# Macaron block: two ternary-weight feed-forward layers around a gated linear recurrence

A Trainium2 kernel in raw Bass, and a series of changes to it. Each change is traced through the code, then its result is given.

The kernel keeps all of `X` in SBUF, in groups of four 128-row tiles, and passes over the groups three times: a feed-forward layer, a gated recurrence and a second feed-forward layer, each added back into `X`. In a feed-forward step PE transposes the normalised rows into `T`, `up` fills `U01` and `U23`, ACT applies Gelu and splits the result with DVE into fp16 parts `h_hi` and `h_lo`, `gram` puts the row sums of squares on a masked diagonal in `G` (in the last step, in `T`), and `down` writes one bank of `Y` (in the last step, `U01`). DVE also takes the layer-norm statistics, runs the scan and adds results into `X`, while Pool computes roots and scales. Each engine runs its own program inside one block, and counting semaphores alone order them, including every reuse of a PSUM bank. Loads of `X` come from SP with one semaphore per group, and stores wait for the counts that mark the final additions.

## The inputs

The reference program's inputs, by name, type and shape:

~~~text
L0_attn_x: float32 [32, 256, 128]
L0_attn_Wf: float32 [128, 128]
L0_attn_Wi: float32 [128, 128]
L0_attn_Wh: float32 [128, 128]
L0_ffn_w_up: float32 [512, 128]
L0_ffn_w_down: float32 [128, 512]
~~~

## The kernel

This version passes the check below. Parts that the changes do not touch are left out, as marked.

~~~python
from contextlib import ExitStack
import concourse.bass as bass
from concourse import mybir
F32 = mybir.dt.float32
F16 = mybir.dt.float16
BF16 = mybir.dt.bfloat16
ALU = mybir.AluOpType
ACT = mybir.ActivationFunctionType
AXIS = mybir.AxisListType
P = 128
TILES = 4
GT = TILES * P
LN_EPS = 1e-5
RMS_EPS = 1e-8
H_SPLIT = 0.5
XN_SPLIT = 4096.0
POOL_TILES = 2
BY_ACT = 4
HALF = P // 2
OFF_DIAGONAL = -float(2 ** 60)
def build_macaron(nc, x_in, w_f, w_i, w_h, w_up, w_down, x_out):
    batch, seq, d = x_in.shape
    dff = w_up.shape[0]
    chunks = dff // P
    tiles = batch * seq // P
    groups = tiles // TILES
    assert d == P and chunks == 4 and GT % seq == 0 and groups % 2 == 0
    x_src = x_in.rearrange("b s d -> (b s) d").rearrange("(n p) d -> p n d", p=P)
    x_dst = x_out.rearrange("b s d -> (b s) d").rearrange("(n p) d -> p n d", p=P)
    with ExitStack() as ctx:
        def sb(name, shape, dt=F32):
            return ctx.enter_context(nc.sbuf_tensor(name, shape, dt))
        def sem(name):
            return ctx.enter_context(nc.semaphore(name))
        X = sb("X", [P, tiles, d])
# ... lines 36 to 40 left out
        minus_half = sb("minus_half", [P, TILES])
        up_raw = sb("up_raw", [P, chunks, d])
        down_raw = sb("down_raw", [P, dff])
        gate_raw = sb("gate_raw", [P, 3, d])
# ... lines 45 to 48 left out
        up_w = sb("up_w", [P, dff], F16)
        down_w = sb("down_w", [P, chunks, d], F16)
        down_w_half = sb("down_w_half", [P, chunks, d], F16)
        gate_w = sb("gate_w", [P, 3, d])
        st = sb("st", [P, 3, 2, TILES, 6])
        mv = [sb(f"mv{l}", [P, tiles, 4]) for l in range(3)]
        neg_mean = [sb(f"neg_mean{l}", [P, tiles]) for l in range(3)]
        shift = [None, sb("shift1", [P, tiles]), sb("shift2", [P, 2 * TILES])]
        rstd1 = sb("rstd1", [P, tiles])
        scale = [sb("scale0", [P, tiles, 2]), None, sb("scale2", [P, tiles, 2])]
        var_eps = sb("var_eps", [P, 2, TILES])
        root = [sb(f"root{l}", [P, 2, TILES, 4]) for l in range(3)]
# ... lines 61 to 63 left out
        xt_lo = sb("xt_lo", [P, 2, GT], F16)
        h_hi = sb("h_hi", [P, 2, chunks, GT], F16)
        h_lo = sb("h_lo", [P, 2, chunks, GT], F16)
        square_junk = sb("square_junk", [P, 2, TILES, P], BF16)
        ssq = sb("ssq", [P, 2, TILES])
# ... lines 69 to 77 left out
        T = ctx.enter_context(nc.psum_tensor("T", [P, GT], F32))
        G = ctx.enter_context(nc.psum_tensor("G", [P, TILES, P], F32))
        U01 = ctx.enter_context(nc.psum_tensor("U01", [P, 2, GT], F32))
        U23 = ctx.enter_context(nc.psum_tensor("U23", [P, 2, GT], F32))
        Y = ctx.enter_context(nc.psum_tensor("Y", [P, 2, TILES, d], F32))
        U = [U01, U23]
        Z = [[U01[:, 0, :], U01[:, 1, :], U23[:, 0, :]],
             [U23[:, 1, :], Y[:, 0].rearrange("p t d -> p (t d)"), Y[:, 1].rearrange("p t d -> p (t d)")]]
        O = G
        def z(g):
            if g == 1:
                return [Z[1][0], Z[0][0], Z[0][1]]
            return [Z[0][0], Z[1][1], Z[0][2]] if g == 2 else Z[g % 2]
        LAST = 2 * groups - 1
        scaled = cand[:, 0, :].rearrange("p (t d) -> p t d", d=d)
        def gram_of(F):
            return T[:].rearrange("p (t e) -> p t e", e=P) if F == LAST else G
        def down_tile(F, t):
            return U01[:, t // 2, t % 2 * d:(t % 2 + 1) * d] if F == LAST else Y[:, F % 2, t, :]
        total = [G[:, 0, 0:1], U23[:, 1, 0:1]]
        x_loaded = [sem(f"x_loaded{g}") for g in range(groups)]
        x_stored = sem("x_stored")
        w_up_loaded, w_down_loaded, w_gate_loaded = sem("w_up_loaded"), sem("w_down_loaded"), sem("w_gate_loaded")
        consts_set, ident_zero, floor_set = sem("consts_set"), sem("ident_zero"), sem("floor_set")
        wsum_done, wtotal_done, limit_done = sem("wsum_done"), sem("wtotal_done"), sem("limit_done")
        mask_done = sem("mask_done")
        signs_done, ternary_done = sem("signs_done"), sem("ternary_done")
        w_turned, gate_taken = sem("w_turned"), sem("gate_taken")
        var_first, den_first, xn_first = sem("var_first"), sem("den_first"), sem("xn_first")
        stats_done = [sem(f"stats_done{l}") for l in range(3)]
        mv_done = [sem(f"mv_done{l}") for l in range(3)]
        var_set = [sem(f"var_set{l}") for l in range(3)]
        root_done = [sem(f"root_done{l}") for l in range(3)]
        den_done = [sem(f"den_done{l}") for l in range(3)]
        rstd_done = [sem(f"rstd_done{l}") for l in range(3)]
        shift_done = [None, sem("shift_done1"), sem("shift_done2")]
        xn_act_ready = sem("xn_act_ready")
        xn_ready, xt_ready, xt_taken, hi_ready = sem("xn_ready"), sem("xt_ready"), sem("xt_taken"), sem("hi_ready")
        up_ready, gelu_done = sem("up_ready"), sem("gelu_done")
        h_hi_done, h_lo_done, w_halved = sem("h_hi_done"), sem("h_lo_done"), sem("w_halved")
        gram_done, ssq_done, rms_ready = sem("gram_done"), sem("ssq_done"), sem("rms_ready")
        rms_den_done, y_scale_done = sem("rms_den_done"), sem("y_scale_done")
        down_done, ffn_added, last_added = sem("down_done"), sem("ffn_added"), sem("last_added")
        scaled_done, pool_added, rows_added = sem("scaled_done"), sem("pool_added"), sem("rows_added")
        last_down = sem("last_down")
        gate_ready, sig_done, cand_done = sem("gate_ready"), sem("sig_done"), sem("cand_done")
        inject_done, scan_done = sem("inject_done"), sem("scan_done")
        turned_back, rnn_added = sem("turned_back"), sem("rnn_added")
        block = ctx.enter_context(nc.Block())
        def cols(g, n=TILES):
            return slice(g * TILES, g * TILES + n)
        def rides_with(F):
            l, k = (0, F) if F < groups else (2, F - groups)
            return (l, k + 5) if k + 5 < groups else None
        def rider(l, g):
            return None if g < 5 else g - 5 if l == 0 else g - 5 + groups
        alone = [F for F in range(2 * groups) if not rides_with(F)]
        def rstd(l, c):
            return rstd1[:, c:c + 1] if l == 1 else scale[l][:, c, 0:1]
        def y_factor(F, t):
            if not rides_with(F):
                return y_scale[:, F % 4, t:t + 1]
            l, g = rides_with(F)
            return scale[l][:, g * TILES + t, 1:2]
        def y_ready(engine, F):
            if rides_with(F):
                l, g = rides_with(F)
                engine.wait_ge(rstd_done[l], g + 1)
            else:
                engine.wait_ge(y_scale_done, alone.index(F) + 1)
        def by_both(n):
            return groups + 2 <= n <= 2 * groups
        def of_ffn(F):
            return F % groups
        def diagonal_by_max(F):
            return F >= 2 * groups - 4 or F == groups - 2
        def up_within_down(F):
            return 2 * groups - 4 <= F < LAST
        @block.sync
        def _(sp):
            for g in range(groups):
                sp.dma_start(X[:, cols(g), :], x_src[:, cols(g), :]).then_inc(x_loaded[g], 16)
                if g == 1:
                    sp.dma_start(up_raw[:], w_up.rearrange("(c p) d -> p c d", p=P)).then_inc(w_up_loaded, 16)
                    sp.dma_start(down_raw[:], w_down).then_inc(w_down_loaded, 16)
                    for n, w in enumerate((w_h, w_i, w_f)):
                        sp.dma_start(gate_raw[:, n, :], w).then_inc(w_gate_loaded, 16)
            for g in range(groups - 2):
                sp.wait_ge(ffn_added, groups + g + 1)
                sp.dma_start(x_dst[:, cols(g), :], X[:, cols(g), :]).then_inc(x_stored, 16)
            sp.wait_ge(last_added, 1)
            sp.dma_start(x_dst[:, tiles - 4:tiles - 2, :], X[:, tiles - 4:tiles - 2, :]).then_inc(x_stored, 16)
            sp.wait_ge(pool_added, 1)
            sp.dma_start(x_dst[:, tiles - 8:tiles - 6, :], X[:, tiles - 8:tiles - 6, :]).then_inc(x_stored, 16)
            sp.wait_ge(rows_added, 1)
            sp.dma_start(x_dst[:, tiles - 6:tiles - 4, :], X[:, tiles - 6:tiles - 4, :]).then_inc(x_stored, 16)
            sp.wait_ge(x_stored, 16 * (groups + 2))
        @block.gpsimd
        def _(pool):
# ... lines 177 to 184 left out
            def gram_constants():
                eng.memset(ident16[:], 0.0).then_inc(ident_zero, 1)
                eng.memset(off_diag[:], OFF_DIAGONAL).then_inc(ident_zero, 1)
                pool.wait_ge(ident_zero, 3)
                eng.affine_select(out=ident16[:], in_=ident16[:], compare_op=ALU.not_equal, fill=1.0, base=0,
                                  pattern=[[-1, P]], channel_multiplier=1).then_inc(consts_set, 1)
                for n in range(2):
                    eng.affine_select(out=off_diag[:], in_=off_diag[:], compare_op=ALU.not_equal, fill=0.0, base=-n * HALF,
                                      pattern=[[0, TILES], [-1, HALF]], channel_multiplier=1).then_inc(mask_done, 1)
                    pool.wait_ge(mask_done, n + 1)
            def ln_moments(l, g):
                pool.wait_ge(mv_done[l], g + 1)
                eng.tensor_scalar(mv[l][:, cols(g), 2], mv[l][:, cols(g), 1], RMS_EPS ** 2, LN_EPS * RMS_EPS ** 2,
                                  ALU.mult, ALU.add).then_inc(var_set[l], 1)
                eng.tensor_scalar(neg_mean[l][:, cols(g)], mv[l][:, cols(g), 0], -1.0, 1.0,
                                  ALU.mult, ALU.mult).then_inc(var_set[l], 1)
            def ln_roots(l, g):
                F = rider(l, g)
                w = 2 if F is None else 3
                pool.wait_ge(var_set[l], 2 * (g if l == 0 else g + 1))
                if F is not None:
                    pool.wait_ge(ssq_done, F + 1)
                eng.tensor_tensor(root[l][:, g % 2, :, 0:w], mv[l][:, cols(g), 1:1 + w], half[:, :, 0:w],
                                  ALU.pow).then_inc(root_done[l], 1)
                pool.wait_ge(root_done[l], g + 1)
                if F is None:
                    eng.tensor_tensor(den[l][:, g % 2, :, 0], root[l][:, g % 2, :, 0], root[l][:, g % 2, :, 1],
                                      ALU.add).then_inc(den_done[l], 1)
# ... lines 213 to 216 left out
            def first_roots():
                pool.wait_ge(var_first, 1)
                eng.tensor_tensor(root[0][:, 0, :, 0:2], mv[0][:, cols(0), 1:3], half[:, :, 0:2], ALU.pow).then_inc(root_done[0], 1)
            def rnn_scales(g):
                pool.wait_ge(var_set[1], 2 * (g + 1))
                eng.tensor_tensor(rstd1[:, cols(g)], var_eps[:, g % 2, :], minus_half[:],
                                  ALU.pow).then_inc(rstd_done[1], 1)
                pool.wait_ge(rstd_done[1], g + 1)
                eng.tensor_tensor(shift[1][:, cols(g)], neg_mean[1][:, cols(g)], rstd1[:, cols(g)],
                                  ALU.mult).then_inc(shift_done[1], 1)
# ... lines 227 to 236 left out
            def rms_step(F):
                par = F % 2
                pool.wait_ge(ssq_done, F + 1)
                eng.tensor_tensor(rms[:, par, :], ssq[:, par, :], half[:, :, 0], ALU.pow).then_inc(rms_ready, 1)
                pool.wait_ge(rms_ready, alone.index(F) + 1)
                eng.tensor_scalar(rms_den[:, F % 4, :], rms[:, par, :], 2.0 / dff ** 0.5, 2.0 * H_SPLIT * RMS_EPS,
                                  ALU.mult, ALU.add).then_inc(rms_den_done, 1)
            def inject_step(g):
                pool.wait_ge(cand_done, g + 1)
                pool.wait_ge(sig_done, 3 * g + 2)
                if g >= 2:
                    pool.wait_ge(scan_done, g - 1)
                eng.tensor_tensor(inject[:, g % 2, :], sig_i[:, g % 2, :], cand[:, g % 2, :], ALU.mult).then_inc(inject_done, 1)
# ... lines 250 to 311 left out
        def _(act):
            eng = nc.scalar
            act.preload_act_table(ACT.Gelu)
            def weight_magnitude(n):
                act.wait_ge(w_turned, n + 1)
                eng.activation(magnitude[:, n, :], Y[:, n].rearrange("p t d -> p (t d)"), ACT.Abs,
                               accum_out=abs_sum[:, n:n + 1]).then_inc(wsum_done, 1)
            def weight_signs(n):
                eng.activation(signs[:, n, :], Y[:, n].rearrange("p t d -> p (t d)"), ACT.Sign).then_inc(signs_done, 1)
            def high_part(F):
                n = F if F < groups else F + groups
                act.wait_ge(xt_ready, n + 1)
                if F >= 2:
                    act.wait_ge(up_ready, 2 * F - 2)
                eng.mul(xt_hi[:, F % 2, :], T[:], XN_SPLIT).then_inc(hi_ready, 1)
            def rnn_moments(g):
                act.wait_ge(mv_done[1], g + 1)
                if g >= 2:
                    act.wait_ge(rstd_done[1], g - 1)
                eng.activation(var_eps[:, g % 2, :], mv[1][:, cols(g), 1], ACT.Copy, bias=LN_EPS).then_inc(var_set[1], 1)
                eng.mul(neg_mean[1][:, cols(g)], mv[1][:, cols(g), 0], -1.0).then_inc(var_set[1], 1)
            def last_moments(g):
                act.wait_ge(mv_done[2], g + 1)
                eng.activation(mv[2][:, cols(g), 2], mv[2][:, cols(g), 1], ACT.Copy, bias=LN_EPS * RMS_EPS ** 2,
                               scale=RMS_EPS ** 2).then_inc(var_set[2], 1)
                eng.mul(neg_mean[2][:, cols(g)], mv[2][:, cols(g), 0], -1.0).then_inc(var_set[2], 1)
            def norm_tile(n, t):
                l, g = divmod(n, groups)
                act.wait_ge(shift_done[l], g + 1)
                act.wait_ge(xt_ready, n - 1)
                c = g * TILES + t
                eng.activation(xn[:, n % 2, t, :], X[:, c, :], ACT.Identity, bias=shift[l][:, c:c + 1],
                               scale=rstd(l, c)).then_inc(xn_act_ready, 1)
            def gelu(F, part):
                act.wait_ge(up_ready, 2 * F + part + 1)
                eng.activation(U[part][:], U[part][:], ACT.Gelu, scale=1.0 / XN_SPLIT).then_inc(gelu_done, 1)
            def h_high(F, part):
                act.wait_ge(gelu_done, 2 * F + part + 1)
                if F >= 2:
                    act.wait_ge(down_done, F - 1)
                eng.mul(h_hi[:, F % 2, 2 * part:2 * part + 2, :], U[part][:], H_SPLIT).then_inc(h_hi_done, 1)
            def scale_rows(F):
                y_ready(act, F)
                act.wait_ge(down_done, F + 1)
                for t in range(TILES):
                    m = eng.activation(scaled[:, t, :], down_tile(F, t), ACT.Identity, scale=y_factor(F, t))
                m.then_inc(scaled_done, 1)
            def gelu_chunk(c):
                if c == 0:
                    act.wait_ge(up_ready, 2 * LAST + 2)
                eng.activation(U[1][:, c, :], U[1][:, c, :], ACT.Gelu, scale=1.0 / XN_SPLIT).then_inc(gelu_done, 1)
            def h_high_chunk(c):
                act.wait_ge(gelu_done, 2 * LAST + 2 + c)
                eng.mul(h_hi[:, LAST % 2, 2 + c, :], U[1][:, c, :], H_SPLIT).then_inc(h_hi_done, 1)
            def copy_turned(g):
                act.wait_ge(xt_ready, groups + g + 1)
                if g >= 2:
                    act.wait_ge(gate_ready, 3 * (g - 1))
                eng.copy(xt[:, g % 2, :], T[:]).then_inc(xt_taken, 1)
            def gate(g, n):
                act.wait_ge(gate_ready, 3 * g + n + 1)
                if n == 1 and g >= 2:
                    act.wait_ge(inject_done, g - 1)
                out = (sig_h[:, g % 2, :], sig_i[:, g % 2, :], z(g)[2])[n]
                eng.activation(out, z(g)[n], ACT.Sigmoid).then_inc(sig_done, 1)
            def turned(n):
                if groups <= n < 2 * groups:
                    copy_turned(n - groups)
                elif n < 3 * groups:
                    high_part(n if n < groups else n - groups)
            def sum_squares(F):
                act.wait_ge(gram_done, F + 1)
                if not rides_with(F) and alone.index(F) >= 2:
                    act.wait_ge(rms_ready, alone.index(F) - 1)
                for t in range(TILES):
                    if rides_with(F):
                        l, g = rides_with(F)
                        m = eng.activation(square_junk[:, F % 2, t, 0:HALF], G[:, t, 0:HALF], ACT.Relu, scale=4.0 / dff,
                                           accum_out=mv[l][:, g * TILES + t, 3:4])
                    else:
                        m = eng.activation(square_junk[:, F % 2, t, 0:HALF], G[:, t, 0:HALF], ACT.Relu,
                                           accum_out=ssq[:, F % 2, t:t + 1])
                m.then_inc(ssq_done, 1)
# ... lines 395 to 463 left out
            for k in range(1, groups):
                ffn(groups + k, 2 * groups + k + 1)
            scale_rows(LAST - 1)
            act.wait_ge(last_added, 2)
            eng.dma_start(x_dst[:, tiles - 2:tiles, :], X[:, tiles - 2:tiles, :]).then_inc(x_stored, 16)
        @block.tensor
        def _(pe):
            def weight_total(n):
                pe.wait_ge(wsum_done, n + 1)
                pe.matmul(total[n], ones[:], abs_sum[:, n:n + 1], start=True, stop=True).then_inc(wtotal_done, 1)
            def turn_first():
                for t in range(TILES):
                    pe.wait_ge(xn_first, t + 1)
                    m = pe.transpose(T[:, t * P:(t + 1) * P], xn[:, 0, t, :], ident[:])
                m.then_inc(xt_ready, 1)
            def turn(n):
                pe.wait_ge(xn_ready, n)
                if by_both(n):
                    pe.wait_ge(xn_act_ready, 2 * (n - groups - 1))
                pe.wait_ge(xt_taken, n)
                for t in range(TILES):
                    m = pe.transpose(T[:, t * P:(t + 1) * P], xn[:, n % 2, t, :], ident[:])
                m.then_inc(xt_ready, 1)
            def up(F, part):
                n = F if F < groups else F + groups
                if part == 0:
                    pe.wait_ge(xt_taken, n + 1)
                if F == 0:
                    pe.wait_ge(ternary_done, 1)
                elif F == groups:
                    pe.wait_ge(sig_done, 3 * groups - 4 + 2 * part)
                    pe.wait_ge(cand_done, groups - 1 + part)
                    if part == 1:
                        pe.wait_ge(scan_done, groups - 1)
                else:
                    pe.wait_ge(h_lo_done, 2 * F + part - 1)
                for c in range(2):
                    f0 = (2 * part + c) * P
                    pe.matmul(U[part][:, c, :], up_w[:, f0:f0 + P], xt_hi[:, F % 2, :], start=True, stop=False)
                    m = pe.matmul(U[part][:, c, :], up_w[:, f0:f0 + P], xt_lo[:, F % 2, :], start=False, stop=True)
                m.then_inc(up_ready, 1)
            def gram(F, part=None):
                pe.wait_ge(h_lo_done, 2 * F + (1 if part == 0 else 2))
                if part != 1:
                    gram_free(F)
                    mask(F)
                for t in range(TILES):
                    for c in range(chunks) if part is None else (2 * part, 2 * part + 1):
                        m = products(F, t, c, t == TILES - 1 and c == chunks - 1)
                if part != 0:
                    m.then_inc(gram_done, 1)
            def gram_free(F):
                if F == 0:
                    pe.wait_ge(consts_set, 5)
                    pe.wait_ge(mask_done, 2)
                    pe.wait_ge(gate_taken, 1)
                elif F == groups:
                    pe.wait_ge(rnn_added, groups)
                if F >= 1:
                    pe.wait_ge(ssq_done, F)
            def mask(F):
                for n in range(2):
                    pe.matmul(gram_of(F)[n * HALF:(n + 1) * HALF, :, 0:HALF], ident16[:, n * HALF:(n + 1) * HALF], off_diag[:],
                              start=True, stop=False, tile_position=(0, n * HALF))
            def products(F, t, c, last):
                for right in (h_hi, h_lo):
                    for n in range(2):
                        e = slice(t * P + n * HALF, t * P + (n + 1) * HALF)
                        m = pe.matmul(gram_of(F)[n * HALF:(n + 1) * HALF, t, 0:HALF], h_hi[:, F % 2, c, e], right[:, F % 2, c, e],
                                      start=False, stop=last and right is h_lo, tile_position=(0, n * HALF))
                return m
            def last_gram(c):
                pe.wait_ge(h_lo_done, 2 * LAST + max(c, 1))
                if c == 0:
                    mask(LAST)
                for t in range(TILES):
                    m = products(LAST, t, c, t == TILES - 1 and c == chunks - 1)
                if c == chunks - 1:
                    m.then_inc(gram_done, 1)
            def down(F, rows=range(TILES)):
                par = F % 2
                if F == 0:
                    pe.wait_ge(w_halved, 1)
                if 2 <= F < LAST and 0 in rows:
                    pe.wait_ge(ffn_added, F - 1)
                for t in rows:
                    for c in range(chunks):
                        for part, w in ((h_hi, down_w), (h_lo, down_w_half)):
                            m = pe.matmul(down_tile(F, t), part[:, par, c, t * P:(t + 1) * P], w[:, c, :],
                                          start=(c == 0 and part is h_hi), stop=(c == chunks - 1 and part is h_lo))
                    if F == LAST and t % 2 == 1:
                        m.then_inc(last_down, 1)
                if TILES - 1 in rows and F < LAST:
                    m.then_inc(down_done, 1)
            def gate(g, n):
                if n == 0:
                    pe.wait_ge(xt_taken, groups + g + 1)
                if g == 0:
                    pe.wait_ge(h_lo_done, 2 * groups - 1 if n < 2 else 2 * groups)
                elif g == 1:
                    if n == 0:
                        pe.wait_ge(h_lo_done, 2 * groups)
                    elif n == 1:
                        pe.wait_ge(cand_done, 1)
                    else:
                        pe.wait_ge(sig_done, 2)
                elif g == 2:
                    if n == 0:
                        pe.wait_ge(sig_done, 5)
                    elif n == 1:
                        pe.wait_ge(ffn_added, groups - 1)
                    else:
                        pe.wait_ge(scan_done, 1)
                elif g == 3:
                    if n == 0:
                        pe.wait_ge(cand_done, 2)
                    elif n == 1:
                        pe.wait_ge(sig_done, 8)
                    else:
                        pe.wait_ge(ffn_added, groups)
                elif n == 0:
                    pe.wait_ge(cand_done, g - 1)
                    pe.wait_ge(sig_done, 3 * (g - 1))
                    pe.wait_ge(scan_done, g - 1)
                pe.matmul(z(g)[n], gate_w[:, n, :], xt[:, g % 2, :], start=True, stop=True).then_inc(gate_ready, 1)
            def turn_back(g):
                pe.wait_ge(scan_done, g + 1)
                if g == 0:
                    pe.wait_ge(ssq_done, groups)
                else:
                    pe.wait_ge(rnn_added, g)
                for t in range(TILES):
                    m = pe.transpose(O[:, t, :], hidden[:, g % 2, t * P:(t + 1) * P], ident[:])
                m.then_inc(turned_back, 1)
            def keep_busy(out, n):
                for _ in range(n):
                    pe.matmul(out, ones[:], ones[:], start=True, stop=True)
            pe.wait_ge(consts_set, 4)
            keep_busy(U01[:, 0, 0:P], 13)
            pe.wait_ge(w_up_loaded, 16)
            for c in range(chunks):
                m = pe.transpose(Y[:, 0, c, :], up_raw[:, c, :], ident[:])
            m.then_inc(w_turned, 1)
            keep_busy(U01[:, 0, 0:P], 3)
            weight_total(0)
            turn_first()
            pe.wait_ge(w_down_loaded, 16)
            for c in range(chunks):
                m = pe.transpose(Y[:, 1, c, :], down_raw[:, c * P:(c + 1) * P], ident[:])
            m.then_inc(w_turned, 1)
            pe.wait_ge(w_gate_loaded, 48)
            pe.wait_ge(limit_done, 1)
            for n in range(3):
                m = pe.transpose(G[:, n, :], gate_raw[:, n, :], ident[:])
            m.then_inc(w_turned, 1)
            up(0, 0)
            weight_total(1)
            turn(1)
            pe.wait_ge(limit_done, 2)
            up(0, 1)
            keep_busy(Y[:, 0, 0, :], 7)
            for k in range(1, groups):
                up(k, 0)
                turn(k + 1)
                gram(k - 1, 0)
                up(k, 1)
                gram(k - 1, 1)
                down(k - 1)
            turn(groups + 1)
            for n in range(3):
                gate(0, n)
            gate(1, 0)
            turn(groups + 2)
            gate(1, 1)
            gate(1, 2)
            gram(groups - 1)
            down(groups - 1)
            turn_back(0)
            for r in range(2, groups - 1):
# ... lines 643 to 656 left out
            pe.wait_ge(sig_done, 3 * groups - 1)
            keep_busy(Y[:, 0, 0, :], 4)
            up(groups + 1, 0)
            turn_back(groups - 1)
            for k in range(1, groups):
                if k > 1 and not up_within_down(groups + k - 1):
                    up(groups + k, 0)
                if k + 1 < groups:
                    turn(2 * groups + k + 1)
                halves = 1 < k and not up_within_down(groups + k - 1)
                if halves:
                    gram(groups + k - 1, 0)
                up(groups + k, 1)
                gram(groups + k - 1, 1 if halves else None)
                if up_within_down(groups + k):
                    down(groups + k - 1, range(0, 2))
                    up(groups + k + 1, 0)
                    down(groups + k - 1, range(2, TILES))
                elif k < groups - 1:
                    down(groups + k - 1)
            down(LAST - 1, [0])
            last_gram(0)
            last_gram(1)
            last_gram(2)
            down(LAST - 1, [1])
            last_gram(3)
            down(LAST - 1, [2, 3])
            down(LAST)
        @block.vector
        def _(dve):
            vec = nc.vector
            def weight_limit(n):
                dve.wait_ge(wtotal_done, n + 1)
                vec.tensor_scalar(limit[:, n:n + 1], total[n], 0.5 / (dff * d), None, ALU.mult).then_inc(limit_done, 1)
            def ternary(n):
                dve.wait_ge(signs_done, n + 1)
                dve.wait_ge(limit_done, n + 1)
                out = down_w[:].rearrange("p c d -> p (c d)") if n else up_w[:]
                vec.scalar_tensor_tensor(out=out, in0=magnitude[:, n, :], scalar=limit[:, n:n + 1], in1=signs[:, n, :],
                                         op0=ALU.is_gt, op1=ALU.mult).then_inc(ternary_done, 1)
            def stats(l, g, part=range(TILES)):
                dve.wait_ge(x_loaded[g], 16)
                for t in part:
                    m = vec.bn_stats(st[:, l, g % 2, t, :], X[:, g * TILES + t, :])
                if TILES - 1 in part:
                    m.then_inc(stats_done[l], 1)
            def mean_var(l, g):
                dve.wait_ge(stats_done[l], g + 1)
                for t in range(TILES):
                    m = vec.bn_aggr(mv[l][:, g * TILES + t, 0:2], st[:, l, g % 2, t, :])
                m.then_inc(mv_done[l], 1)
            def scales(l, g):
                dve.wait_ge(den_done[l], g if l == 0 else g + 1)
                if rider(l, g) is None:
                    vec.reciprocal(scale[l][:, cols(g), 0], den[l][:, g % 2, :, 0]).then_inc(rstd_done[l], 1)
                else:
                    vec.reciprocal(scale[l][:, cols(g), :], den[l][:, g % 2]).then_inc(rstd_done[l], 1)
            def shift_last(g):
                dve.wait_ge(rstd_done[2], g + 1)
                vec.tensor_tensor(shift[2][:, cols(g)], neg_mean[2][:, cols(g)], scale[2][:, cols(g), 0],
                                  ALU.mult).then_inc(shift_done[2], 1)
            def first_variances():
                dve.wait_ge(mv_done[0], 1)
                vec.tensor_scalar(mv[0][:, cols(0), 2], mv[0][:, cols(0), 1], RMS_EPS ** 2, LN_EPS * RMS_EPS ** 2,
                                  ALU.mult, ALU.add).then_inc(var_first, 1)
            def early_moments(g):
                dve.wait_ge(mv_done[0], g + 1)
                vec.tensor_scalar(mv[0][:, cols(g), 2], mv[0][:, cols(g), 1], RMS_EPS ** 2, LN_EPS * RMS_EPS ** 2,
                                  ALU.mult, ALU.add).then_inc(var_set[0], 1)
                vec.tensor_scalar(neg_mean[0][:, cols(g)], mv[0][:, cols(g), 0], -1.0, None, ALU.mult).then_inc(var_set[0], 1)
            def first_norm():
                dve.wait_ge(root_done[0], 1)
# ... lines 729 to 736 left out
            def low_part(F):
                dve.wait_ge(hi_ready, F + 1)
                vec.scalar_tensor_tensor(out=xt_lo[:, F % 2, :], in0=T[:], scalar=XN_SPLIT, in1=xt_hi[:, F % 2, :],
                                         op0=ALU.mult, op1=ALU.subtract).then_inc(xt_taken, 1)
            def h_low(F, part):
                dve.wait_ge(h_hi_done, 2 * F + part + 1)
                vec.scalar_tensor_tensor(out=h_lo[:, F % 2, 2 * part:2 * part + 2, :], in0=h_hi[:, F % 2, 2 * part:2 * part + 2, :],
                                         scalar=-1.0 / H_SPLIT, in1=U[part][:], op0=ALU.mult, op1=ALU.add).then_inc(h_lo_done, 1)
            def halve_down():
                dve.wait_ge(ternary_done, 2)
                vec.tensor_scalar(down_w_half[:], down_w[:], H_SPLIT, None, ALU.mult).then_inc(w_halved, 1)
            def h_low_chunk(c):
                dve.wait_ge(h_hi_done, 2 * LAST + 2 + c)
                vec.scalar_tensor_tensor(out=h_lo[:, LAST % 2, 2 + c, :], in0=h_hi[:, LAST % 2, 2 + c, :],
                                         scalar=-1.0 / H_SPLIT, in1=U[1][:, c, :], op0=ALU.mult, op1=ALU.add).then_inc(h_lo_done, 1)
            def sum_squares(F):
                dve.wait_ge(gram_done, F + 1)
                dve.wait_ge(rms_ready, alone.index(F) - 1)
                vec.tensor_reduce(ssq[:, F % 2, :], gram_of(F)[:, :, 0:HALF], AXIS.X, ALU.max).then_inc(ssq_done, 1)
            def scale_y(F):
                dve.wait_ge(rms_den_done, alone.index(F) + 1)
                vec.reciprocal(y_scale[:, F % 4, :], rms_den[:, F % 4, :]).then_inc(y_scale_done, 1)
            def add_ffn(F):
                y_ready(dve, F)
                if F < LAST:
                    dve.wait_ge(down_done, F + 1)
                for t in range(TILES):
                    if F == LAST:
                        dve.wait_ge(last_down, t // 2 + 1)
                    xt_ = X[:, of_ffn(F) * TILES + t, :]
                    m = vec.scalar_tensor_tensor(out=xt_, in0=down_tile(F, t), scalar=y_factor(F, t), in1=xt_,
                                                 op0=ALU.mult, op1=ALU.add)
                    if F == LAST and t % 2 == 1:
                        m.then_inc(last_added, 1)
                if F < LAST:
                    m.then_inc(ffn_added, 1)
            def add_scaled_rows():
                dve.wait_ge(scaled_done, 1)
                vec.tensor_tensor(X[:, tiles - 6:tiles - 4, :], scaled[:, 2:4, :], X[:, tiles - 6:tiles - 4, :],
                                  ALU.add).then_inc(rows_added, 1)
            def candidate(g):
                dve.wait_ge(sig_done, 3 * g + 1)
                if g >= 2:
                    dve.wait_ge(inject_done, g - 1)
                vec.scalar_tensor_tensor(out=cand[:, g % 2, :], in0=z(g)[0], scalar=0.5, in1=sig_h[:, g % 2, :],
                                         op0=ALU.add, op1=ALU.max).then_inc(cand_done, 1)
# ... lines 783 to 789 left out
                    m = vec.tensor_tensor_scan(hidden[:, g % 2, part], z(g)[2][:, part], inject[:, g % 2, part],
                                               0.5, ALU.mult, ALU.add)
                m.then_inc(scan_done, 1)
            def add_rnn(g):
                dve.wait_ge(turned_back, g + 1)
                vec.tensor_tensor(X[:, cols(g), :], O[:], X[:, cols(g), :], ALU.add).then_inc(rnn_added, 1)
            later = [(l, g, t) for l in (1, 2) for g in range(groups) for t in range(TILES)]
            def later_stats(s):
                room = 0 if s < groups - 9 else 1 if s < groups - 5 else 5 if groups - 4 <= s < groups else 4
                for _ in range(min(room, len(later))):
                    l, g, t = later.pop(0)
                    if t == 0:
                        dve.wait_ge(ffn_added if l == 1 else rnn_added, g + 1)
                    m = vec.bn_stats(st[:, l, g % 2, t, :], X[:, g * TILES + t, :])
                    if t == TILES - 1:
                        m.then_inc(stats_done[l], 1)
                        mean_var(l, g)
            def finish_ffn(E):
                if not rides_with(E):
                    scale_y(E)
                if E == LAST - 2:
                    scale_y(E + 1)
                add_ffn(E)
            stats(0, 0)
            mean_var(0, 0)
            first_variances()
            stats(0, 1)
            mean_var(0, 1)
            early_moments(1)
# ... lines 819 to 822 left out
            low_part(0)
            stats(0, 2)
            mean_var(0, 2)
            early_moments(2)
            weight_limit(1)
            stats(0, 3)
            mean_var(0, 3)
            low_part(1)
# ... lines 831 to 834 left out
            halve_down()
            stats(0, 4)
            mean_var(0, 4)
            scales(0, 3)
            low_part(2)
            h_low(1, 0)
            stats(0, 5, range(3))
            h_low(1, 1)
            stats(0, 5, [3])
            mean_var(0, 5)
            scales(0, 4)
            stats(0, 6)
            mean_var(0, 6)
            for k in range(2, groups):
                if k + 1 < groups:
                    low_part(k + 1)
                h_low(k, 0)
                if 3 < k < groups - 3:
                    scales(0, k + 3)
                h_low(k, 1)
                if k <= 3:
                    scales(0, k + 3)
                if diagonal_by_max(k - 1):
                    sum_squares(k - 1)
                if k + 5 < groups:
                    stats(0, k + 5)
                    mean_var(0, k + 5)
                if k == groups - 1:
                    finish_ffn(k - 2)
                    candidate(0)
                    later_stats(k)
                else:
                    later_stats(k)
                    finish_ffn(k - 2)
            scan(0)
            candidate(1)
            finish_ffn(groups - 2)
            later_stats(groups + 1)
            scan(1)
            add_rnn(0)
            finish_ffn(groups - 1)
            candidate(2)
            later_stats(groups + 2)
            add_rnn(1)
            for s in range(groups + 3, 2 * groups - 2):
                r = s - groups
                scan(r - 1)
                candidate(r)
                later_stats(s)
                add_rnn(r - 1)
            scales(2, 0)
            shift_last(0)
            scan(groups - 3)
            candidate(groups - 2)
            later_stats(2 * groups - 2)
            scan(groups - 2)
            low_part(groups)
# ... lines 892 to 900 left out
            add_rnn(groups - 1)
            later_stats(2 * groups)
            scales(2, 3)
            for q in range(1, groups):
                s, F = 2 * groups + q, groups + q
                if q == 2:
                    scales(2, q + 2)
                if F < LAST:
                    low_part(F + 1)
                h_low(F, 0)
                if 2 < q < groups - 3:
                    scales(2, q + 3)
                if F < LAST:
                    h_low(F, 1)
                    if q == 2:
                        scales(2, q + 3)
                    if diagonal_by_max(F - 1):
                        sum_squares(F - 1)
                else:
                    h_low_chunk(0)
                    sum_squares(F - 1)
                    h_low_chunk(1)
                    sum_squares(F)
                later_stats(s)
                if q >= 2:
                    finish_ffn(F - 2)
            finish_ffn(LAST)
            add_scaled_rows()
def kernel(**inputs):
    import numpy as np
    import concourse.bacc as bacc
    from concourse.bass_utils import run_bass_kernel_spmd as run
    names = ["L0_attn_x", "L0_attn_Wf", "L0_attn_Wi", "L0_attn_Wh", "L0_ffn_w_up", "L0_ffn_w_down"]
    nc = bacc.Bacc("TRN2", target_bir_lowering=False, num_devices=1)
    arrays, args = {}, []
    for name in names:
        a = np.ascontiguousarray(inputs[name])
        arrays[f"in_{name}"] = a
        args.append(nc.dram_tensor(f"in_{name}", a.shape, mybir.dt.from_np(a.dtype), kind="ExternalInput").ap())
    out = nc.dram_tensor("out_x", arrays["in_L0_attn_x"].shape, F32, kind="ExternalOutput").ap()
    build_macaron(nc, *args, out)
    return run(nc, [arrays], core_ids=[0]).results[0]["out_x"]
~~~

## The check

Each version is built for the chip and then run in the instruction-level simulator with its race detector on. The run must end, and the outputs must be finite and agree with the reference within bounds. A version can fail by a data race (a PSUM bank conflict among them), a semaphore race, a deadlock, NaN or inf, wrong values, a read of memory that it has not written, or a refusal by the build. The simulator fills memory that was never written with NaN and refuses most reads of bytes that still belong to an earlier tile.

## Change 1, to the kernel above

~~~diff
--- before.py
+++ after.py
@@ -151,6 +151,8 @@
             return F % groups
         def diagonal_by_max(F):
             return F >= 2 * groups - 4 or F == groups - 2
+        def last_tile_late(F):
+            return 1 <= F < groups - 2 or groups < F < 2 * groups - 5
         def up_within_down(F):
             return 2 * groups - 4 <= F < LAST
         @block.sync
@@ -502,17 +504,8 @@
                     pe.matmul(U[part][:, c, :], up_w[:, f0:f0 + P], xt_hi[:, F % 2, :], start=True, stop=False)
                     m = pe.matmul(U[part][:, c, :], up_w[:, f0:f0 + P], xt_lo[:, F % 2, :], start=False, stop=True)
                 m.then_inc(up_ready, 1)
-            def gram(F, part=None):
-                pe.wait_ge(h_lo_done, 2 * F + (1 if part == 0 else 2))
-                if part != 1:
-                    gram_free(F)
-                    mask(F)
-                for t in range(TILES):
-                    for c in range(chunks) if part is None else (2 * part, 2 * part + 1):
-                        m = products(F, t, c, t == TILES - 1 and c == chunks - 1)
-                if part != 0:
-                    m.then_inc(gram_done, 1)
-            def gram_free(F):
+            def gram(F):
+                pe.wait_ge(h_lo_done, 2 * F + 2)
                 if F == 0:
                     pe.wait_ge(consts_set, 5)
                     pe.wait_ge(mask_done, 2)
@@ -521,6 +514,11 @@
                     pe.wait_ge(rnn_added, groups)
                 if F >= 1:
                     pe.wait_ge(ssq_done, F)
+                mask(F)
+                for t in range(TILES):
+                    for c in range(chunks):
+                        m = products(F, t, c, t == TILES - 1 and c == chunks - 1)
+                m.then_inc(gram_done, 1)
             def mask(F):
                 for n in range(2):
                     pe.matmul(gram_of(F)[n * HALF:(n + 1) * HALF, :, 0:HALF], ident16[:, n * HALF:(n + 1) * HALF], off_diag[:],
@@ -625,10 +623,11 @@
             for k in range(1, groups):
                 up(k, 0)
                 turn(k + 1)
-                gram(k - 1, 0)
+                if last_tile_late(k - 2):
+                    down(k - 2, [TILES - 1])
                 up(k, 1)
-                gram(k - 1, 1)
-                down(k - 1)
+                gram(k - 1)
+                down(k - 1, range(TILES - 1) if last_tile_late(k - 1) else range(TILES))
             turn(groups + 1)
             for n in range(3):
                 gate(0, n)
@@ -663,17 +662,16 @@
                     up(groups + k, 0)
                 if k + 1 < groups:
                     turn(2 * groups + k + 1)
-                halves = 1 < k and not up_within_down(groups + k - 1)
-                if halves:
-                    gram(groups + k - 1, 0)
+                if last_tile_late(groups + k - 2):
+                    down(groups + k - 2, [TILES - 1])
                 up(groups + k, 1)
-                gram(groups + k - 1, 1 if halves else None)
+                gram(groups + k - 1)
                 if up_within_down(groups + k):
                     down(groups + k - 1, range(0, 2))
                     up(groups + k + 1, 0)
                     down(groups + k - 1, range(2, TILES))
                 elif k < groups - 1:
-                    down(groups + k - 1)
+                    down(groups + k - 1, range(TILES - 1) if last_tile_late(groups + k - 1) else range(TILES))
             down(LAST - 1, [0])
             last_gram(0)
             last_gram(1)
@@ -756,11 +754,11 @@
             def scale_y(F):
                 dve.wait_ge(rms_den_done, alone.index(F) + 1)
                 vec.reciprocal(y_scale[:, F % 4, :], rms_den[:, F % 4, :]).then_inc(y_scale_done, 1)
-            def add_ffn(F):
+            def add_ffn(F, rows=range(TILES)):
                 y_ready(dve, F)
                 if F < LAST:
                     dve.wait_ge(down_done, F + 1)
-                for t in range(TILES):
+                for t in rows:
                     if F == LAST:
                         dve.wait_ge(last_down, t // 2 + 1)
                     xt_ = X[:, of_ffn(F) * TILES + t, :]
@@ -768,7 +766,7 @@
                                                  op0=ALU.mult, op1=ALU.add)
                     if F == LAST and t % 2 == 1:
                         m.then_inc(last_added, 1)
-                if F < LAST:
+                if F < LAST and TILES - 1 in rows:
                     m.then_inc(ffn_added, 1)
             def add_scaled_rows():
                 dve.wait_ge(scaled_done, 1)
@@ -804,7 +802,12 @@
                     if t == TILES - 1:
                         m.then_inc(stats_done[l], 1)
                         mean_var(l, g)
+            def in_halves(E):
+                return rides_with(E) and E % groups >= 2
             def finish_ffn(E):
+                if in_halves(E):
+                    add_ffn(E, range(2, TILES))
+                    return
                 if not rides_with(E):
                     scale_y(E)
                 if E == LAST - 2:
@@ -851,6 +854,8 @@
                 h_low(k, 0)
                 if 3 < k < groups - 3:
                     scales(0, k + 3)
+                if in_halves(k - 2):
+                    add_ffn(k - 2, range(2))
                 h_low(k, 1)
                 if k <= 3:
                     scales(0, k + 3)
@@ -910,6 +915,8 @@
                 h_low(F, 0)
                 if 2 < q < groups - 3:
                     scales(2, q + 3)
+                if in_halves(F - 2):
+                    add_ffn(F - 2, range(2))
                 if F < LAST:
                     h_low(F, 1)
                     if q == 2:
~~~

The change issues each gram whole, defers the last row tile of many `down` calls into the next loop turn, and splits some `add_ffn` calls into two halves. Two things are to be checked: whether `add_ffn(k - 2, range(2))` ahead of `h_low(k, 1)` waits only on work PE reaches without that `h_low`, and whether `h_high` overwrites `h_hi` only after the deferred `down` tile has read it.

In turn k DVE issues `h_low(k, 0)`, `scales(0, k + 3)`, then the first half. `rides_with(k - 2)` is `(0, k + 3)`, so `y_ready` wants the `rstd_done[0]` that this `scales` raises; behind it stands `ssq_done` k - 1, from `gram(k - 2)`, which needs `h_lo_done` 2k - 2. The half also waits for `down_done` k - 1. PE issues `down(k - 2, [TILES - 1])` after `up(k, 0)` and `turn(k + 1)`, ahead of `up(k, 1)`. `h_low(k, 0)` itself followed `h_high(k, 0)`, which waited for that same count. In the second sweep `scales(2, q + 3)` and `down(groups + k - 2, [TILES - 1])` stand likewise. No needed work lies behind `h_low(k, 1)`.

`h_high(F, part)` waits for `down_done` F - 1, and `down` raises it only when `TILES - 1 in rows`. The Trainium skill's page "TensorE: Matmul & The Clock Gate" has matmuls complete in program order, so that count ends every read of `h_hi[:, F % 2]` by `gram(F - 2)` and by all four tiles of `down(F - 2)`.

`ffn_added` likewise rises only with row 3, so `down(F)` reuses a fully read bank of `Y`.

Verdict: it passes the check.

Result: the version passed the check.

## Change 2, on top of change 1

~~~diff
--- before.py
+++ after.py
@@ -93,8 +93,9 @@
         def gram_of(F):
             return T[:].rearrange("p (t e) -> p t e", e=P) if F == LAST else G
         def down_tile(F, t):
-            return U01[:, t // 2, t % 2 * d:(t % 2 + 1) * d] if F == LAST else Y[:, F % 2, t, :]
+            return U[t // 2][:, t % 2, 0:d] if F == LAST else Y[:, F % 2, t, :]
         total = [G[:, 0, 0:1], U23[:, 1, 0:1]]
+        x_first = sem("x_first")
         x_loaded = [sem(f"x_loaded{g}") for g in range(groups)]
         x_stored = sem("x_stored")
         w_up_loaded, w_down_loaded, w_gate_loaded = sem("w_up_loaded"), sem("w_down_loaded"), sem("w_gate_loaded")
@@ -157,7 +158,9 @@
             return 2 * groups - 4 <= F < LAST
         @block.sync
         def _(sp):
-            for g in range(groups):
+            sp.dma_start(X[:, 0:2, :], x_src[:, 0:2, :]).then_inc(x_first, 16)
+            sp.dma_start(X[:, 2:TILES, :], x_src[:, 2:TILES, :]).then_inc(x_loaded[0], 16)
+            for g in range(1, groups):
                 sp.dma_start(X[:, cols(g), :], x_src[:, cols(g), :]).then_inc(x_loaded[g], 16)
                 if g == 1:
                     sp.dma_start(up_raw[:], w_up.rearrange("(c p) d -> p c d", p=P)).then_inc(w_up_loaded, 16)
@@ -549,7 +552,7 @@
                         for part, w in ((h_hi, down_w), (h_lo, down_w_half)):
                             m = pe.matmul(down_tile(F, t), part[:, par, c, t * P:(t + 1) * P], w[:, c, :],
                                           start=(c == 0 and part is h_hi), stop=(c == chunks - 1 and part is h_lo))
-                    if F == LAST and t % 2 == 1:
+                    if F == LAST:
                         m.then_inc(last_down, 1)
                 if TILES - 1 in rows and F < LAST:
                     m.then_inc(down_done, 1)
@@ -693,8 +696,11 @@
                 vec.scalar_tensor_tensor(out=out, in0=magnitude[:, n, :], scalar=limit[:, n:n + 1], in1=signs[:, n, :],
                                          op0=ALU.is_gt, op1=ALU.mult).then_inc(ternary_done, 1)
             def stats(l, g, part=range(TILES)):
-                dve.wait_ge(x_loaded[g], 16)
                 for t in part:
+                    if g == 0 and t == 0:
+                        dve.wait_ge(x_first, 16)
+                    elif t == part[0] or g == 0 and t == 2:
+                        dve.wait_ge(x_loaded[g], 16)
                     m = vec.bn_stats(st[:, l, g % 2, t, :], X[:, g * TILES + t, :])
                 if TILES - 1 in part:
                     m.then_inc(stats_done[l], 1)
@@ -760,7 +766,7 @@
                     dve.wait_ge(down_done, F + 1)
                 for t in rows:
                     if F == LAST:
-                        dve.wait_ge(last_down, t // 2 + 1)
+                        dve.wait_ge(last_down, t + 1)
                     xt_ = X[:, of_ffn(F) * TILES + t, :]
                     m = vec.scalar_tensor_tensor(out=xt_, in0=down_tile(F, t), scalar=y_factor(F, t), in1=xt_,
                                                  op0=ALU.mult, op1=ALU.add)
@@ -794,7 +800,9 @@
             later = [(l, g, t) for l in (1, 2) for g in range(groups) for t in range(TILES)]
             def later_stats(s):
                 room = 0 if s < groups - 9 else 1 if s < groups - 5 else 5 if groups - 4 <= s < groups else 4
-                for _ in range(min(room, len(later))):
+                later_tiles(room)
+            def later_tiles(n):
+                for _ in range(min(n, len(later))):
                     l, g, t = later.pop(0)
                     if t == 0:
                         dve.wait_ge(ffn_added if l == 1 else rnn_added, g + 1)
@@ -852,6 +860,8 @@
                 if k + 1 < groups:
                     low_part(k + 1)
                 h_low(k, 0)
+                if k == 2:
+                    stats(0, k + 5, range(3))
                 if 3 < k < groups - 3:
                     scales(0, k + 3)
                 if in_halves(k - 2):
@@ -861,9 +871,15 @@
                     scales(0, k + 3)
                 if diagonal_by_max(k - 1):
                     sum_squares(k - 1)
+                if k == 2:
+                    finish_ffn(k - 2)
+                    stats(0, k + 5, [3])
+                elif k + 5 < groups:
+                    stats(0, k + 5)
                 if k + 5 < groups:
-                    stats(0, k + 5)
                     mean_var(0, k + 5)
+                if k == 2:
+                    continue
                 if k == groups - 1:
                     finish_ffn(k - 2)
                     candidate(0)
@@ -913,6 +929,8 @@
                 if F < LAST:
                     low_part(F + 1)
                 h_low(F, 0)
+                if q == 2:
+                    later_tiles(3)
                 if 2 < q < groups - 3:
                     scales(2, q + 3)
                 if in_halves(F - 2):
@@ -928,9 +946,13 @@
                     sum_squares(F - 1)
                     h_low_chunk(1)
                     sum_squares(F)
-                later_stats(s)
-                if q >= 2:
+                if q == 2:
                     finish_ffn(F - 2)
+                    later_tiles(1)
+                else:
+                    later_stats(s)
+                    if q > 2:
+                        finish_ffn(F - 2)
             finish_ffn(LAST)
             add_scaled_rows()
 def kernel(**inputs):
~~~

The change spreads the last `down` over the four banks of `U01` and `U23`, signals it per tile, splits the first load of `X`, and reorders some statistics. Two things are to be checked: whether all reads of `U23` by `h_low_chunk` end before `down(LAST)` writes there, and whether every `bn_stats` on group 0 follows the DMA that fills its tile.

On PE `down(LAST)` follows `last_gram(3)`, which waits for `h_lo_done` at 2 * LAST + 3. Each earlier F gives two increments, `h_low(LAST, 0)` gives one, and `h_low_chunk(0)` and `h_low_chunk(1)` give the last two. The count therefore includes both reads of `U23` and the last read of `U01`; ACT's `h_high_chunk` precedes them through `h_hi_done`. The four tiles now lie in four banks. PE raises `last_down` once per tile and `add_ffn` waits for t + 1, so DVE reads a finished bank while PE writes the next.

`X[:, 0:2, :]` signals `x_first` and `X[:, 2:TILES, :]` signals `x_loaded[0]`, 16 on each. `stats(0, 0)` waits for the first before t = 0 and the second before t = 2, so tiles 1 and 3 are covered too. Partial calls on groups 5 and 7 wait at `t == part[0]`.

At k = 2 the moved `finish_ffn(0)` needs `rstd_done[0]` 6, from the `scales(0, 5)` just ahead of it, and `down(0)`, which PE issues in turn k = 1. Neither needs the statistics behind it.

Verdict: it passes the check.

Result: the version passed the check.

## Change 3, on top of change 1

~~~diff
--- before.py
+++ after.py
@@ -766,7 +766,7 @@
                                                  op0=ALU.mult, op1=ALU.add)
                     if F == LAST and t % 2 == 1:
                         m.then_inc(last_added, 1)
-                if F < LAST and TILES - 1 in rows:
+                if F < LAST:
                     m.then_inc(ffn_added, 1)
             def add_scaled_rows():
                 dve.wait_ge(scaled_done, 1)
~~~

The change makes `add_ffn` increment `ffn_added` at the end of every call with `F < LAST`, whichever rows the call covers. Two things are to be checked: whether the `ffn_added` count that `down(F)` awaits means all four tiles of `Y[:, F % 2]` have been read, and whether the count `sp` awaits before each store means that whole group of `X` is final.

`down(F)` starts with `pe.wait_ge(ffn_added, F - 1)`, written for one increment per finished F. DVE calls `stats(0, 6)` and `groups` is even, so `groups` is at least 8 and `in_halves(2)` is true. `add_ffn(0)` and `add_ffn(1)` bring the count to 2. In turn k = 4 `add_ffn(2, range(2))` now brings it to 3, with rows 2 and 3 of `Y[:, 0]` still unread. DVE then issues `h_low(4, 1)`, and only later `finish_ffn(2)`, which reads those rows.

PE in turn k = 5 needs `xt_taken` 6 from `low_part(5)`, `h_lo_done` 10 from `h_low(4, 1)` and `ssq_done` 4 before `down(4, range(TILES - 1))`, whose wait is for `ffn_added` 3. All of these can hold before `finish_ffn(2)` runs. Its first matmul writes `Y[:, 0, 0, :]`, in the same bank as `Y[:, 0, 3, :]`, which DVE reads with nothing between them.

The stores are wrong too: group 0 goes out at `groups + 1`, but the first sweep alone now gives `groups + (groups - 7)`, before `add_ffn(groups)`. That is met later than `down(4)`.

Verdict: it fails with a data race.

Result: the version failed with a data race.

~~~text
PsumBankConflict: PSUM bank conflict (core 0): PE WRITE(Y) and the earlier DVE READ(Y) both use PSUM bank 6, partitions 0-31, and nothing orders them: the earlier instruction is DVE instruction #131 and engine PE is only synchronized with DVE instructions through #121. Two engines may not access one 2048-byte PSUM bank within the same 32-partition quadrant at the same time, reads included and whether or not their bytes overlap (here partitions 0-127 on DVE and 0-127 on PE): the bank is one single-ported RAM per partition and the hardware does not arbitrate. On trn2 the NEFF runs to completion and NRT reports TRAINIUM_NC_ERROR_TYPE_PSUM_COLLISION (NRT_EXEC_COMPLETED_WITH_ERR, code 1004), a colliding read can return corrupted data and a colliding Activation or DVE write is mostly dropped; measured for every pairing of a PE write, an Activation read or write and a DVE read or write in one block, clean across quadrants and across banks. Order the two with a semaphore wait, or put them on different banks. (neuron-cc's scheduler fences such pairs, in a pass concourse does not run; Tile serializes the accesses to each PSUM bank.)
[cut]
~~~
